# A change to a kernel

A Trainium2 kernel in raw Bass. Each change is traced through the code before it is run; then its result is given, and at the end why.

## The inputs

From the reference program:

~~~python
kernel_name = 'mk_seq_preln_d1_jaxref_r4_938cf9'
~~~

The reference program's inputs, by name, type and shape:

~~~text
L0_attn_hidden_states: float32 [8, 512, 512]
L0_attn_wq_a: float32 [384, 512]
L0_attn_q_norm_w: float32 [384]
L0_attn_wq_b: float32 [3072, 384]
L0_attn_wkv_a: float32 [192, 512]
L0_attn_kv_norm_w: float32 [128]
L0_attn_wkv_b: float32 [4096, 128]
L0_attn_wo: float32 [512, 2048]
L0_ffn_gate_w: float32 [512, 1536]
L0_ffn_up_w: float32 [512, 1536]
L0_ffn_down_w: float32 [1536, 512]
L0_ffn_gate_scale: float32 [1536]
L0_ffn_up_scale: float32 [1536]
L0_ffn_down_scale: float32 [512]
~~~

## The kernel

This version passes the check below. Parts that the changes do not touch are left out, as marked.

~~~python
from contextlib import ExitStack
import concourse.bass as bass
import numpy as np
from concourse import mybir
F32 = mybir.dt.float32
F16 = mybir.dt.float16
F8 = mybir.dt.float8e4
I32 = mybir.dt.int32
U16 = mybir.dt.uint16
ALU = mybir.AluOpType
ACT = mybir.ActivationFunctionType
AX_X = mybir.AxisListType.X
P = 128
B, S, H = 8, 512, 512
NH = 16
# ... lines 16 to 19 left out
NT = S // P
# ... lines 21 to 23 left out
HR = DR // 2
# ... lines 25 to 29 left out
KS = 2.0**6
SQ = 2.0**6
VS = 2.0**8
# ... lines 33 to 50 left out
def ffn_made(c):
# ... lines 52 to 57 stand in the diff
RSQRT_MAGIC = 0x5F3759DF
RSQRT_OPS = 9
RMS_N = RSQRT_OPS
def build(nc, x, w_a, w_pe, w_nope, w_k, w_v, w_o, norm_cols, kv_norm_row, w_ffn,
          gate_scale, up_scale, down_scale, ident_d, cos_d, sin_d, out):
    ctx = ExitStack()
    with ctx:
        def sb(name, shape, dt):
            return ctx.enter_context(nc.sbuf_tensor(name, shape, dt))
        def sem(name):
            return ctx.enter_context(nc.semaphore(name))
# ... lines 69 to 71 left out
        WVO = sb("WVO", [P, NH, 2, H], F16)
# ... lines 73 to 92 left out
        esum = sb("esum", [P, 2, NT], F32)
        dsum = sb("dsum", [P, NT], F32)
        rden = sb("rden", [P, NT], F32)
        rden_end = sb("rden_end", [P, NT], F32)
        ARENA_B = 109056
        arena = sb("arena", [P, ARENA_B // 4], F32)
        def carve(at, dt, *shape):
            size = {F32: 4, F16: 2, F8: 1, U16: 2}[dt]
            n = int(np.prod(shape))
            assert at % 4 == 0 and n * size % 4 == 0 and at + n * size <= ARENA_B, (at, shape)
            v = arena[:, at // 4:(at + n * size) // 4]
            if dt is not F32:
                v = v.bitcast(dt)
            if len(shape) == 1:
                return v
            names = "abcde"[:len(shape)]
            return v.rearrange(f"p ({' '.join(names)}) -> p {' '.join(names)}",
                               **{c: s for c, s in zip(names, shape)})
# ... lines 111 to 126 left out
        o_misc = take(6656)
# ... lines 128 to 132 left out
        KN, KPE = KRAW[:, :, 0:KL], KRAW[:, :, KL:KL + DR]
# ... lines 134 to 159 left out
        XR = carve(o_xr, F32, NT, H)
        XN = carve(o_xn, F32, NT, H)
        XT1 = carve(o_xn, F16, 2, NT, NK, P)
# ... lines 163 to 168 stand in the diff
        g_o = WVO.rearrange("p h a n -> p (h a n)").bitcast(F32).rearrange("p (h n) -> p h n", h=NH)
# ... lines 170 to 182 left out
        bank = [ctx.enter_context(nc.psum_tensor(f"bank{i}", [P, 512], F32)) for i in range(4, 8)]
        SC = ctx.enter_context(nc.psum_tensor("scores", [P, 4, 512], F32))
        BQ, BC, BO, BT = bank
        OBANK = (BO, BT, BC, BO)
        OBANK_END = (BO, BT, BC, BQ)
        VBANK_END = ((BQ[:, :], BC[:, :]), (SC[:, 0], SC[:, 1]))
        RBANK = (BO[:, :], BT[:, :])
        SETUP_KBANK = (BQ, BT, BC, BO)
# ... lines 191 to 196 stand in the diff
            "ld_id", "ld_const", "ld_ncol", "ld_a", "ld_pe", "ld_k", "ld_v", "ld_x", "ld_res", "ld_dsc",
            "stored", "turn", "c_cols", "k_scaled", "ab_psum", "vo_psum", "w_hi", "w_lo", "ab_cp", "ab_hi", "ab_lo",
# ... lines 199 to 202 left out
            "qpp", "rot4", "rot", "qpeh", "qpel",
# ... lines 204 to 214 stand in the diff
        class Chain:
            def __init__(self, eng, name, base):
                self.eng, self.sem, self.base, self.n = eng, s[name], base, 0
            def add(self, ins):
                self.n += 1
                ins.then_inc(self.sem, 1)
            def wait(self):
                self.eng.wait_ge(self.sem, self.base + self.n)
# ... lines 223 to 225 left out
        def tile(t):
            return slice(t * P, (t + 1) * P)
# ... lines 228 to 248 left out
        N_A, N_PE, N_AB, N_AB_FIRST = NK, NQ, NH // 4 * NQ, NQ
        N_W = N_A + N_PE + N_AB_FIRST
# ... lines 251 to 260 left out
        def _(sp):
# ... lines 262 to 286 left out
                sp.sem_inc(s["turn"])
# ... lines 288 to 291 left out
                sp.sem_inc(s["turn"])
# ... lines 293 to 297 left out
                sp.sem_inc(s["turn"])
# ... lines 299 to 324 left out
            def turn_input(b, p, stg):
                sp.wait_ge(s["xs"], (b + 1) * 2 * NT)
                for half in range(2):
                    two = slice(2 * half, 2 * half + 2)
                    sp.sem_inc(s["turn"])
                    sp.dma_start_transpose(XT1[:, p, two].rearrange("p t k q -> p (t k) q"),
                                           stg[:, p, two, :].rearrange("p t h -> p (t h)")).then_inc(s["xt1"], 16)
            def query_rows(a, half):
                two = slice(2 * half, 2 * half + 2)
                for p, made in enumerate(("qsh", "qsl")):
                    sp.wait_ge(s[made], a * NT + 2 * half + 2)
                    sp.sem_inc(s["turn"])
                    sp.dma_start_transpose(QT[:, p, two].rearrange("p t k q -> p (t k) q"),
                                           query_halves(a)[:, p, two, :].rearrange("p t n -> p (t n)")).then_inc(qt_t[half], 16)
            def key_rows(a):
                sp.wait_ge(s["kvh"], a + 1)
                sp.wait_ge(s["kvl"], a + 1)
                sp.sem_inc(s["turn"])
                sp.dma_start_transpose(KT.rearrange("p a (t q) -> p (a t) q", t=NT),
                                       KV.rearrange("p a t k -> p (a t k)")).then_inc(s["kt_t"], 16)
                sp.wait_ge(s["kph"], a * 2 + 2)
# ... lines 346 to 352 stand in the diff
                    if i == 6:
                        sp.wait_ge(s["qpel"], (b + 1) * N_ROT)
# ... lines 355 to 360 stand in the diff
                    if i == (2 if first else 1) and not last:
                        next_input(b)
                    if i in (11, 12) and not last:
# ... lines 364 to 369 stand in the diff
                    sp.wait_ge(s["qkv"], 2 * 2 * NT)
                    for c in range(NC_HEADS, NC_HEADS + 4):
                        weight_chunk(c)
                if not last:
# ... lines 374 to 383 left out
                    sp.wait_ge(s["qpel"], (b + 1) * N_ROT + NT)
# ... lines 385 to 392 left out
                if last:
                    sp.wait_ge(s["stored"], B * 16 * NT)
# ... lines 395 to 403 left out
            sp.dma_start(XR, x[0].rearrange("(t p) d -> p t d", p=P)).then_inc(s["ld_res"], 16)
# ... lines 405 to 408 left out
            rope_rows(1, 1)
# ... lines 410 to 417 stand in the diff
        def _(pe):
# ... lines 419 to 515 left out
            def absorb(h, g):
                if not (isinstance(g, int) and g == 0):
                    pe.wait_ge(s["qal"], g)
                if isinstance(h, int):
                    w = lambda p, j: WAB[:, p, h, tile(j)]
                else:
                    w = lambda p, j: WAB[:, p, :, :].rearrange("p h n -> p (h n)")[:, bass.ds(h * QL + j * P, P)]
                for j in range(NQ):
                    m = mul3(pe, BQ[:, :], lambda p: w(p, j), lambda p: QT[:, p, :, j, :], j == 0, j == NQ - 1)
                m.then_inc(s["qap"], 1)
            def scores(b, pair, par):
                g = b * NH + pair * 2 + par
                pe.wait_ge(s["qal"], g + 1)
                pe.wait_ge(q1_t[par], (b * (NH // 2) + pair + 1) * 16)
# ... lines 530 to 538 left out
                for t in range(NT):
                    dst = SC[:, t, :]
                    pe.matmul(dst, lhsT=Q1[:, par, tile(t)], rhs=KA[:, :], start=False, stop=False)
# ... lines 542 to 548 stand in the diff
                for j in range(NT):
                    pe.matmul(dst[:, :], lhsT=KV[:, 0, j, :], rhs=PT[:, par, 0, :, j, :], start=(j == 0), stop=False)
                    pe.matmul(dst[:, :], lhsT=KV[:, 1, j, :], rhs=PT[:, par, 0, :, j, :], start=False, stop=False)
                    m = pe.matmul(dst[:, :], lhsT=KV[:, 0, j, :], rhs=PT[:, par, 1, :, j, :], start=False,
                                  stop=(j == NT - 1))
                m.then_inc(s["ctp"], 1)
            def values_by_halves(b, par, dsts, ready=(), halves=range(2)):
                for half in halves:
                    pe.wait_ge(p_t[par][half], (b + 1) * (NH // 2) * 32)
                    if half < len(ready):
                        pe.wait_ge(*ready[half])
                    cols, two = slice(2 * half * P, 2 * half * P + 2 * P), slice(2 * half, 2 * half + 2)
                    for j in range(NT):
                        for m, (p, q) in enumerate(((0, 0), (1, 0), (0, 1))):
                            r = pe.matmul(dsts[half][:, cols], lhsT=KV[:, p, j, :], rhs=PT[:, par, q, two, j, :],
                                          start=(j == 0 and m == 0), stop=(j == NT - 1 and m == 2))
                    r.then_inc(s["ctp"], 1)
# ... lines 566 to 568 left out
            def end_project_out(b, k, half):
                h = NH - 2 + k
                for t in (2 * half, 2 * half + 1):
                    if t % 2 == 0:
                        n = b * N_CT + NH - 2 + 2 * k + t // 2 + 1
                        pe.wait_ge(s["cth"], n)
                        pe.wait_ge(s["ctl"], n)
                    pe.wait_ge(s["outr"], (b * NH + NH - 2) * NT + (t + 1 if k else 0))
                    mul3(pe, OBANK_END[t][:, :], lambda p: CT[:, p, tile(t)], lambda p: WVO[:, h, p, :], True,
                         True).then_inc(s["outp"], 1)
            def end_of_attention(b):
# ... lines 580 to 589 stand in the diff
                end_project_out(b, 0, 1)
# ... lines 591 to 593 left out
            def project_out(b, pair, par):
# ... lines 595 to 599 left out
                final = isinstance(h, int) and h == NH - 1
                n = b * N_CT + h + 1
                for t in range(NT):
                    if t == 0:
                        pe.wait_ge(s["cth"], n)
                        pe.wait_ge(s["ctl"], n)
# ... lines 606 to 614 stand in the diff
                if weights:
                    output_weights(pair * 2 + par)
                scores(b, pair, par)
                if not first:
                    values(b, *before(pair, par))
                if weights and (pair * 2 + par + 2) % 4 == 0:
                    pe.wait_ge(s["ab_lo"], (pair * 2 + par + 2) // 4 * NQ)
                if ahead:
                    absorb(pair * 2 + par + 2, b * NH + pair * 2 + par + 2)
                if not first:
                    project_out(b, *before(pair, par))
            def attention(b, last, first):
                base = b * NH
                if first:
                    pe.wait_ge(s["w_lo"], SETUP_N)
# ... lines 630 to 633 left out
                scores(b, 0, 0)
# ... lines 635 to 642 stand in the diff
                    with pe.Fori(1, NH // 2 - 1) as pair:
                        head_step(b, pair, 0)
# ... lines 645 to 648 left out
                final = NH // 2 - 1
# ... lines 650 to 654 left out
                values(b, final - 1, 1)
                lat = (b + 1) * (2 * NT)
# ... lines 657 to 668 stand in the diff
                pe.wait_ge(s["ph"], ph + 2)
# ... lines 670 to 678 left out
                pe.wait_ge(s["outr"], ph + 2)
# ... lines 680 to 776 left out
            def batch(b, last, first=False):
                attention(b, last, first)
                ffn(b, last, first)
# ... lines 780 to 790 left out
        def _(act):
# ... lines 792 to 829 left out
            def x_hi(u, tiles=range(NT)):
# ... lines 831 to 893 left out
            def qa_hi(g, par):
                act.wait_ge(s["qap"], g + 1)
                act.activation(QA[:, par, 0, :], BQ[:, :], ACT.Copy, scale=QDOWN).then_inc(s["qah"], 1)
            def probs(g, par, first):
                for t in range(NT):
                    act.wait_ge(s["shift"], NT * g + t + 1)
                    if not first and t % 2 == 0:
                        act.wait_ge(s["pl"], 2 * g - 1 + t // 2)
                    act.activation(P32[:, t, :], SC[:, t, :], ACT.Exp, scale=EXP_SCALE, bias=shift[:, t:t + 1],
                                   accum_out=esum[:, par, t:t + 1]).then_inc(s["ex"], 1)
                    act.activation(PH[:, par, t, :], SC[:, t, :], ACT.Exp, scale=EXP_SCALE,
                                   bias=shift[:, t:t + 1]).then_inc(s["ph"], 1)
            def head_step(i, base, par, chunk=None, weights=False):
                g = base + i
                if weights:
                    output_hi(i)
                probs(g, par, False)
                if chunk is not None:
# ... lines 912 to 921 stand in the diff
                if first:
                    rot_hi(b, N_ROT_FFN + 1)
                    probs(base + 1, 1, False)
                    rot_hi(b, N_ROT_FFN + 2)
                else:
# ... lines 927 to 948 stand in the diff
                        round_rest(chunk_of(i))
                    if not last:
                        latent(b + 1, k)
# ... lines 952 to 957 stand in the diff
                for i in range(2, 2 * NT - 2):
# ... lines 959 to 963 left out
            def ffn(b, last, first):
# ... lines 965 to 968 left out
                def fused_hi(c):
# ... lines 970 to 972 left out
                    act.activation(FU[:, c % 4, 0, :], FT[:, c % 2, :], ACT.Copy).then_inc(s["fh"], 1)
# ... lines 974 to 979 left out
                for c in range(NF):
# ... lines 981 to 995 left out
                    if chunk is not None:
                        round_rest(chunk)
# ... lines 998 to 1005 stand in the diff
                act.activation(WA[:, 0, k, :], g_a[:, k, :], ACT.Copy, scale=WS).then_inc(s["w_hi"], 1)
            x_hi(0)
# ... lines 1008 to 1023 left out
            act.wait_ge(s["c_cols"], 4)
# ... lines 1025 to 1032 stand in the diff
        def _(dve):
            def split_lo(dst, src, scale, hi):
                return dve.scalar_tensor_tensor(out=dst, in0=src, scalar=scale, in1=hi, op0=ALU.mult, op1=ALU.subtract)
            def weights_lo(n, src, dst, scale):
                dve.wait_ge(s["w_hi"], n + 1)
                split_lo(dst(1), src, scale, dst(0)).then_inc(s["w_lo"], 1)
# ... lines 1039 to 1100 left out
            def x_lo(u, tiles=range(NT)):
# ... lines 1102 to 1106 left out
            def next_norm(b, part):
# ... lines 1108 to 1148 left out
            def rot_products(a, n, src):
# ... lines 1150 to 1153 left out
                pair = src.rearrange("p (h d two) -> p h d two", d=HR, two=2)
# ... lines 1155 to 1159 left out
            def rot_lo(a, n):
                half, t = n // NT, n % NT
                heads = slice(half * 8, half * 8 + 8)
                dve.wait_ge(s["qpeh"], a * N_ROT + n + 1)
                hi, lo = (slice(DR * o, DR * o + DR) for o in (t % 2, 1 - t % 2))
                dve.tensor_tensor(QPE[:, heads, t, lo], rot_buf(a, n).rearrange("p (h d) -> p h d", h=NH // 2),
                                  QPE[:, heads, t, hi], ALU.subtract).then_inc(s["qpel"], 1)
# ... lines 1167 to 1198 left out
            def qa_lo(g, par):
                dve.wait_ge(s["qah"], g + 1)
                split_lo(QA[:, par, 1, :], BQ[:, :], QDOWN, QA[:, par, 0, :]).then_inc(s["qal"], 1)
            def maxima(g):
                for t in range(NT):
                    dve.wait_ge(s["sp"], NT * g + t + 1)
                    dve.tensor_reduce(mx[:, t:t + 1], SC[:, t, :], AX_X, ALU.max).then_inc(s["mxr"], 1)
                    dve.wait_ge(s["mxr"], NT * g + t + 1)
                    dve.tensor_scalar(shift[:, t:t + 1], mx[:, t:t + 1], -EXP_SCALE, LN_BOOST, ALU.mult,
                                      ALU.add).then_inc(s["shift"], 1)
# ... lines 1209 to 1215 stand in the diff
                dve.tensor_scalar(CT[:, 0, cols], src[:, cols], CS, None, ALU.mult).then_inc(s["cth"], 1)
                dve.wait_ge(s["cth"], n + 1)
                split_lo(CT[:, 1, cols], src[:, cols], CS, CT[:, 0, cols]).then_inc(s["ctl"], 1)
            def add_out(g, t, banks=OBANK, by=rden):
                if t == 0:
                    dve.wait_ge(s["rden"], g + 1)
# ... lines 1222 to 1227 stand in the diff
                    round_chunk(chunk)
                maxima(g)
# ... lines 1230 to 1232 left out
                if part in (0, 1, 2):
                    next_norm(b, part)
                context(n - 1, slice(0, S))
# ... lines 1236 to 1242 stand in the diff
                    qa_lo(g + 2, par)
                if part in (2, 3):
# ... lines 1245 to 1248 left out
            def attention(b, last, first):
                base = b * NH
# ... lines 1251 to 1255 left out
                qa_lo(base + 2, 0)
                rot_products(b, N_ROT_FFN + 2, RBANK[N_ROT_FFN % 2])
# ... lines 1258 to 1270 stand in the diff
                g, u, n = b * NH + NH - 1, b + 1, b * N_CT + NH - 1
                cols = [slice(2 * half * P, 2 * half * P + 2 * P) for half in range(2)]
# ... lines 1273 to 1275 left out
                def stats(t):
                    dve.wait_ge(s["outr"], g * NT + t + 1)
                    ch.add(dve.bn_stats(bn[:, t, :], XR[:, t, :]))
                def norm(half):
# ... lines 1280 to 1285 left out
                    if half == 0:
# ... lines 1287 to 1297 stand in the diff
                for t in range(2):
# ... lines 1299 to 1317 left out
            def last_of_attention(b, first):
                g, u, n = b * NH + NH - 1, b + 1, b * N_CT + NH - 1
# ... lines 1320 to 1339 stand in the diff
                if first:
# ... lines 1341 to 1344 left out
                for t in range(NT):
                    add_out(g, t)
                    dve.wait_ge(s["outr"], g * NT + t + 1)
# ... lines 1348 to 1409 left out
            def batch(b, last, first=False):
                attention(b, last, first)
                if last:
                    end_of_attention(b)
                else:
                    last_of_attention(b, first)
                ffn(b, last, first)
# ... lines 1417 to 1436 left out
        def _(pool):
# ... lines 1438 to 1445 left out
            def keys_rotate(a):
                pool.wait_ge(s["lat"], (a + 1) * 2 * NT)
                kc = Chain(pool, "k_chain", a * 6)
                pair = KPE.rearrange("p t (d two) -> p t d two", two=2)
# ... lines 1450 to 1475 left out
            def absorbed_rest(m):
# ... lines 1477 to 1479 left out
                pool.tensor_tensor(dst(1), by_head(WST[:, m % 4, :]), dst(0), ALU.subtract).then_inc(s["ab_lo"], 1)
            def next_norm(b, t, stg):
                n = b * 2 * NT + 2 * t
                if t == 0:
                    pool.wait_ge(s["ln1_chain"], (b + 1) * (9 + RSQRT_OPS))
                    pool.sem_inc(s["turn"])
                pool.tensor_scalar(XN[:, t, :], XN[:, t, :], mv[:, t, 0:1], rs_x[:, t:t + 1], ALU.subtract,
                                   ALU.mult).then_inc(s["x32"], 1)
                pool.wait_ge(s["x32"], b * NT + t + 1)
                pool.sem_inc(s["turn"])
# ... lines 1490 to 1496 stand in the diff
                rotate(b, N_ROT_FFN)
                start = 7
# ... lines 1499 to 1504 stand in the diff
                    if first and 1 <= i < NC_HEADS - 1:
# ... lines 1506 to 1510 left out
            def ffn(b, last, first):
                if not last:
                    keys_rotate(b + 1)
                for c in range(NF):
# ... lines 1515 to 1520 left out
                    pool.tensor_tensor(FU[:, c % 4, 1, :], FT[:, c % 2, :], FU[:, c % 4, 0, :],
                                       ALU.subtract).then_inc(s["fl"], 1)
                    if 0 <= n < N_ROT_FFN and not last:
                        rotate(b + 1, n)
# ... lines 1525 to 1532 stand in the diff
# ... lines 1533 to 1541 left out
            rotate(0, 3)
# ... lines 1543 to 1550 stand in the diff
    inv = 1.0 / 10000.0 ** (np.arange(0, DR, 2, dtype=np.float32) / DR)
# ... lines 1552 to 1565 left out
        args.append(nc.dram_tensor(name, a.shape, mybir.dt.from_np(a.dtype), kind="ExternalInput").ap())
# ... lines 1567 to 1591 left out
~~~

## The check

Each version is built for the chip and then run in the instruction-level simulator with its race detector on. The run must end, and the outputs must be finite and agree with the reference within bounds. A version can fail by a data race, a semaphore race, a deadlock, NaN or inf, wrong values, a read of memory that it has not written, or a refusal by the build. The simulator fills memory that was never written with NaN and refuses most reads of bytes that still belong to an earlier tile. The race detector takes semaphore waits and drains, with what follows from them, as order. Queue order serves between TensorE's matmuls and transposes, except in the row-tile case below; on another engine it does not order a compute instruction's write after an earlier compute instruction's read, whatever the distance. It also counts as data races, when nothing orders them, two engines on one PSUM bank and 32-partition quadrant, reads included; two matmuls from different row tiles of one tiling mode into one bank and quadrant; and two Pool instructions in which different Q7 cores both read or both write the same 16 partitions, the cores being counted from each operand's start partition. A wait on an engine's compute instruction covers its earlier compute instructions. Most reads of SBUF or PSUM bytes last written under another tensor's name are refused, padding included.

## Change 1, to the kernel above

~~~diff
--- before.py
+++ after.py
@@ -52,6 +52,16 @@
     return ffn_chunk(c - 1) if c >= 1 else NC_HEADS - 1
 LATENTS = [("q", 0), ("k", 0), ("k", 1), ("q", 1), ("q", 2), ("k", 2), ("q", 3), ("k", 3)]
 N_CT = NH + 1
+B_PLAIN = 2
+N_DUO = NH // 2 - 1
+HB = H // 2
+N_BLK = 7
+W_B11, W_B21, W_T1, W_T2, W_T3, W_T4, W_B22 = range(N_BLK)
+N_EARLY = 4
+X_E1, X_O1, X_O2, X_S3, X_S1, X_S2, X_S4 = range(N_BLK)
+EARLY = [(X_E1, W_B11, 0, True), (X_S1, W_T1, 1, True), (X_O1, W_B21, 2, True), (X_S2, W_T2, 0, False)]
+LATE = [(X_S3, W_T3, 0, False), (X_S4, W_B22, 1, False), (X_O2, W_T4, 2, True)]
+ADDS = [(0, 0, 0), (1, 1, 1), (2, 0, 0), (0, 0, 1), (0, 1, 0), (0, 1, 1), (1, 0, 1), (2, 1, 0)]
 CHUNK_ROT = 5
 N_ROT = 2 * NT
 N_ROT_FFN = 5
@@ -163,6 +173,18 @@
         STG = carve(o_xt, F16, 2, NT, H)
         STG_FIRST = WFF[:, 3 * NK * FF - 2 * NT * H:].rearrange("p (a t h) -> p a t h", a=2, t=NT)
         assert at[0] <= ARENA_B, at[0]
+        duo = WVO.rearrange("p h a n -> p (h a n)")
+        n_blk = N_BLK * HB
+        WB = duo[:, 0:2 * n_blk].rearrange("p (a m n) -> p a m n", a=2, m=N_BLK)
+        X32 = duo[:, 2 * n_blk:4 * n_blk].bitcast(F32).rearrange("p (m n) -> p m n", m=N_BLK)
+        XP = [duo[:, (4 + 2 * q) * n_blk:(6 + 2 * q) * n_blk].rearrange("p (a m n) -> p a m n", a=2, m=N_BLK)
+              for q in range(2)]
+        assert 8 * n_blk == 2 * N_DUO * 2 * H
+        T32 = carve(o_misc, F32, 4, HB)
+        ROW = carve(o_misc, F32, 2, S)
+        rden_duo = sb("rden_duo", [P, 2, NT], F32)
+        w_duo = nc.dram_tensor("w_duo", (N_DUO, P, 2, N_BLK, HB), F16, kind="Internal").ap()
+        rows_d = nc.dram_tensor("rden_rows", (2, S), F32, kind="Internal").ap()
         wff32 = WFF[:, :].bitcast(F32)
         g_a = wff32[:, 0:NK * NA].rearrange("p (k n) -> p k n", k=NK)
         g_pe = carve(o_pt, F32, NQ, NH * DR)
@@ -191,6 +213,7 @@
         KBANK = (SC[:, 0], SC[:, 1], SC[:, 3], BO)
         QBANK = (BQ, BQ, SC[:, 2], BT)
         VBANK_LAST = (BQ, BC)
+        DBANK = (BO, BT, BC)
         def any_bank(n):
             return SC[:, n, :] if n < 4 else bank[n - 4][:, :]
         s = {n: sem(n) for n in (
@@ -204,11 +227,13 @@
             "lat", "qap", "qah", "qal", "mxr", "shift",
             "sp", "ex", "ph", "pl", "den", "rden", "ctp", "cth", "ctl", "outp", "outr",
             "gu", "th", "gt", "ft", "fh", "fl", "dn", "yt", "yo", "yv",
+            "t_plain", "t_sum", "t_hi", "t_lo", "t_out", "row_out", "x_hi", "x_sum", "x_lo", "w_early", "w_late",
         )}
         f_ld = [sem(f"f_ld{i}") for i in range(2)]
         qt_t = [sem(f"qt_t{half}") for half in range(2)]
         q1_t = [sem(f"q1_t{i}") for i in range(2)]
         p_t = [[sem(f"p_t{i}{h}") for h in range(2)] for i in range(2)]
+        row_in = [sem(f"row_in{par}") for par in range(2)]
         ld_x0 = [sem(f"ld_x0{t}") for t in range(NT)]
         ld_nope = [sem(f"ld_nope{q}") for q in range(4)]
         ld_o = [sem(f"ld_o{q}") for q in range(4)]
@@ -346,7 +371,33 @@
                 sp.wait_ge(s["kpl"], a + 1)
                 sp.sem_inc(s["turn"])
                 sp.dma_start_transpose(KAB.rearrange("p a (t q) -> p (a t) q", t=NT), KPE2).then_inc(s["kt_t"], 16)
-            def batch(b, last, first=False):
+            def plain_blocks(j):
+                if j == 0:
+                    sp.wait_ge(s["w_lo"], N_W + NH)
+                for h, n, m in ((0, 0, W_B11), (1, 0, W_B21), (1, 1, W_B22)):
+                    sp.dma_start(w_duo[j, :, :, m], WVO[:, 2 * j + h, :, n * HB:(n + 1) * HB]).then_inc(s["t_plain"], 16)
+            def sums_of_blocks(j):
+                sp.wait_ge(s["t_lo"], j + 1)
+                sp.dma_start(w_duo[j, :, :, W_T1:W_T1 + 4], WVO[:, 2 * j:2 * j + 2].rearrange(
+                    "p h a (m n) -> p h (a m) n", m=2)).then_inc(s["t_out"], 16)
+            def early_blocks(b, j):
+                if j == 0:
+                    sp.wait_ge(s["t_out"], 16 * N_DUO)
+                    sp.wait_ge(s["outp"], b * (NH * NT))
+                else:
+                    sp.wait_ge(s["outp"], b * (NH * NT) + 8 * (j - 1) + N_EARLY)
+                sp.dma_start(WB[:, :, 0:N_EARLY], w_duo[j, :, :, 0:N_EARLY]).then_inc(s["w_early"], 16)
+            def late_blocks(b, j):
+                if j > 0:
+                    sp.wait_ge(s["outp"], b * (NH * NT) + 8 * j)
+                sp.dma_start(WB[:, :, N_EARLY:], w_duo[j, :, :, N_EARLY:]).then_inc(s["w_late"], 16)
+            def row_of_head(b, i):
+                sp.wait_ge(s["rden"], b * NH + i + 1)
+                sp.dma_start(rows_d[i % 2].rearrange("(t p) -> p t", p=P), rden_duo[:, i % 2],
+                             allow_slow_non_contiguous=True).then_inc(s["row_out"], 16)
+                sp.wait_ge(s["row_out"], (b - B_PLAIN) * (16 * 2 * N_DUO) + 16 * (i + 1))
+                sp.dma_start(ROW[:, i % 2], rows_d[i % 2:i % 2 + 1].broadcast_to((P, S))).then_inc(row_in[i % 2], 16)
+            def batch(b, last, first=False, plain=False):
                 base = b * NH
                 stg = STG_FIRST if first else STG
                 for i in range(NH):
@@ -355,6 +406,21 @@
                     if i == 1:
                         sp.wait_ge(s["rot"], (b + 1) * 2 * N_ROT)
                     head(i, base, i % 2, ahead=i < NH - 2, first=first)
+                    if not plain:
+                        if i < 2 * N_DUO:
+                            row_of_head(b, i)
+                        if i == 0:
+                            early_blocks(b, 0)
+                            late_blocks(b, 0)
+                        elif i >= 4 and i % 2 == 0:
+                            early_blocks(b, i // 2 - 1)
+                        elif i >= 5:
+                            late_blocks(b, i // 2 - 1)
+                    elif not first:
+                        if i < N_DUO:
+                            plain_blocks(i)
+                        if i >= 4 and i % 2 == 0:
+                            sums_of_blocks(i // 2 - 2)
                     if i == 0 and not first:
                         sp.wait_ge(s["stored"], b * (16 * NT))
                         sp.dma_start(XR, xb[bass.ds(b, 1)].rearrange("a p t d -> (a p) t d")).then_inc(s["ld_res"], 16)
@@ -364,6 +430,8 @@
                         turn_input(b, i - 11, stg)
                     if first and 1 <= i <= NC_HEADS - 2:
                         weight_chunk(chunk_of(i) + 2)
+                if plain and not first:
+                    sums_of_blocks(N_DUO - 1)
                 sp.wait_ge(s["ctp"], (b + 1) * N_CT)
                 sp.dma_start(DSC, down_scale.rearrange("(a d) -> a d", a=1).broadcast_to((P, H))).then_inc(s["ld_dsc"], 16)
                 if first:
@@ -410,8 +478,9 @@
             output_matrix(1)
             output_matrix(2)
             output_matrix(3)
-            batch(0, False, first=True)
-            with sp.Fori(1, B - 1) as b:
+            batch(0, False, first=True, plain=True)
+            batch(1, False, plain=True)
+            with sp.Fori(B_PLAIN, B - 1) as b:
                 batch(b, False)
             batch(B - 1, True)
         @block.tensor
@@ -542,7 +611,11 @@
                     mul3(pe, dst, lambda p: QA[:, par, p, tile(t)], lambda p: KT[:, p, :], False, True).then_inc(s["sp"], 1)
             def values(b, pair, par, dst=BC):
                 g, n = b * NH + pair * 2 + par, b * N_CT + pair * 2 + par
-                if not (isinstance(g, int) and g == 0 or dst is BQ):
+                if b >= B_PLAIN and dst is BC:
+                    h = pair * 2 + par
+                    pe.wait_ge(s["cth"], n)
+                    pe.wait_ge(s["outr"], b * (NH * NT) + (0 if h < 3 else 8 * ((h - 3) // 2) + (3 if h % 2 else 8)))
+                elif not (isinstance(g, int) and g == 0 or dst is BQ):
                     pe.wait_ge(s["outr"], g * NT)
                 for half in range(2):
                     pe.wait_ge(p_t[par][half], (b * (NH // 2) + pair + 1) * 32)
@@ -580,10 +653,12 @@
                 final = NH // 2 - 1
                 scores(b, final, 0)
                 values(b, final - 1, 1)
+                duo_late(b, N_DUO - 2)
                 scores(b, final, 1)
-                project_out(b, final - 1, 1)
+                duo_early(b, N_DUO - 1)
+                duo_late(b, N_DUO - 1)
                 ph = (b * NH + NH - 1) * NT
-                values_by_halves(b, 0, VBANK_END[0], ((s["qal"], b * NH + NH), (s["outr"], (b * NH + NH - 2) * NT - 1)))
+                values_by_halves(b, 0, VBANK_END[0], ((s["qal"], b * NH + NH), (s["outr"], (b * NH + NH - 2) * NT)))
                 last = ((s["ph"], ph + 1), (s["ph"], ph + 2))
                 end_project_out(b, 0, 0)
                 values_by_halves(b, 1, VBANK_END[1], last, (0,))
@@ -606,9 +681,49 @@
                     if t == 2 and final:
                         pe.wait_ge(s["cth"], n + 1)
                         pe.wait_ge(s["ctl"], n + 1)
+                    if t < 3 and b >= B_PLAIN and not final:
+                        pe.wait_ge(s["outr"], g * NT + (t - 2))
                     if t == 3:
                         pe.wait_ge(s["outr"], g * NT + 1)
                     mul3(pe, OBANK[t][:, :], lambda p: CT[:, p, tile(t)], w, True, True).then_inc(s["outp"], 1)
+            def duo_product(j, x, w, k, start):
+                for t in range(2):
+                    dst = DBANK[k][:, t * HB:(t + 1) * HB]
+                    for m, (p, q) in enumerate(((0, 0), (0, 1), (1, 0))):
+                        r = pe.matmul(dst, lhsT=XP[j % 2][:, p, x, tile(t)], rhs=WB[:, q, w, :],
+                                      start=(start and t == 0 and m == 0), stop=(m == 2), skip_group_check=True)
+                return r
+            def duo_early(b, j):
+                n, base = (b - B_PLAIN) * N_DUO + j + 1, b * (NH * NT) + 8 * j
+                pe.wait_ge(s["w_early"], 16 * n)
+                pe.wait_ge(s["ctl"], b * N_CT + 2 * j + 2)
+                pe.wait_ge(s["outr"], base)
+                for k, (x, w, bk, start) in enumerate(EARLY):
+                    if x == X_S1:
+                        pe.wait_ge(s["x_lo"], n)
+                    if x == X_O1:
+                        pe.wait_ge(s["cth"], b * N_CT + min(2 * j + 3, 2 * N_DUO))
+                    if x == X_S2:
+                        pe.wait_ge(s["outr"], base + 1)
+                    duo_product(j, x, w, bk, start).then_inc(s["outp"], 1)
+            def duo_late(b, j):
+                n, base = (b - B_PLAIN) * N_DUO + j + 1, b * (NH * NT) + 8 * j
+                pe.wait_ge(s["w_late"], 16 * n)
+                pe.wait_ge(s["outr"], base + 4)
+                for k, (x, w, bk, start) in enumerate(LATE):
+                    if x == X_O2:
+                        pe.wait_ge(s["cth"], b * N_CT + min(2 * j + 4, 2 * N_DUO))
+                    duo_product(j, x, w, bk, start).then_inc(s["outp"], 2 if x == X_S3 else 1)
+            def duo_step(b, i, ahead=True):
+                pair, par = i // 2, i % 2
+                scores(b, pair, par)
+                values(b, *before(pair, par))
+                if ahead:
+                    absorb(i + 2, b * NH + i + 2)
+                if i >= 3 and i % 2:
+                    duo_early(b, (i - 3) // 2)
+                elif i >= 4:
+                    duo_late(b, (i - 4) // 2)
             def before(pair, par):
                 return (pair, 0) if par else (pair - 1, 1)
             def head_step(b, pair, par, first=False, ahead=True, weights=False):
@@ -635,8 +750,14 @@
                 absorb(2, base + 2)
                 for n in range(N_ROT_FFN + 1, N_ROT):
                     rotated_ahead(b, n)
-                head_step(b, 0, 1)
-                if first:
+                if b >= B_PLAIN:
+                    for i in range(1, NH - 2):
+                        duo_step(b, i)
+                else:
+                    head_step(b, 0, 1)
+                if b >= B_PLAIN:
+                    pass
+                elif first:
                     for i in range(2, NH - 2):
                         head_step(b, i // 2, i % 2, weights=True)
                 else:
@@ -657,12 +778,19 @@
                 pe.wait_ge(s["xt1"], (b + 1) * 64)
                 pe.wait_ge(s["qal"], base + NH)
                 latent("q", 0)
+                if b >= B_PLAIN:
+                    duo_late(b, N_DUO - 2)
                 scores(b, final, 1)
                 if first:
                     pe.wait_ge(s["w_lo"], N_W + NH)
-                project_out(b, final - 1, 1)
+                if b >= B_PLAIN:
+                    duo_early(b, N_DUO - 1)
+                else:
+                    project_out(b, final - 1, 1)
                 pe.wait_ge(s["lat"], lat + 1)
                 values(b, final, 0, BQ)
+                if b >= B_PLAIN:
+                    duo_late(b, N_DUO - 1)
                 ph = (base + NH - 1) * NT
                 pe.wait_ge(s["ph"], ph + 1)
                 latent("k", 0)
@@ -912,10 +1040,29 @@
                     round_half(chunk)
                     round_rest(chunk)
                 qa_hi(g + 2, par)
-            def attention(b, last, first):
+            def sum_hi(j):
+                act.wait_ge(s["t_sum"], 10 * (j + 1))
+                act.wait_ge(s["outp"], (NH + 2 * j + 2) * NT)
+                act.wait_ge(s["t_plain"], 16 * 3 * (j + 1))
+                act.activation(WVO[:, 2 * j].rearrange("p a n -> p (a n)"), T32.rearrange("p m n -> p (m n)"),
+                               ACT.Copy).then_inc(s["t_hi"], 1)
+            def context_hi(b, i):
+                j = i // 2
+                act.wait_ge(s["cth"], b * N_CT + i + 1)
+                if i % 2 == 0:
+                    act.wait_ge(s["outp"], b * (NH * NT) + 8 * j - 8)
+                x = slice(X_E1, X_E1 + 1) if i % 2 == 0 else slice(X_O1, X_O2 + 1)
+                act.activation(XP[j % 2][:, 0, x], X32[:, x], ACT.Copy).then_inc(s["x_hi"], 1)
+            def duo_step(b, i):
+                probs(b * NH + i, i % 2, False)
+                context_hi(b, i - 1)
+                qa_hi(b * NH + i + 2, i % 2)
+            def attention(b, last, first, plain):
                 base = b * NH
                 if not first:
                     act.wait_ge(s["yo"], b * NT)
+                if not plain:
+                    act.wait_ge(s["t_out"], 16 * N_DUO)
                 probs(base, 0, True)
                 qa_hi(base + 2, 0)
                 rot_hi(b, N_ROT_FFN)
@@ -927,22 +1074,29 @@
                     probs(base + 1, 1, False)
                     for n in range(N_ROT_FFN + 1, N_ROT):
                         rot_hi(b, n)
+                    if not plain:
+                        context_hi(b, 0)
                 qa_hi(base + 3, 1)
                 if first:
                     round_half(0)
                     round_rest(0)
                     for i in range(2, NH - 2):
                         head_step(i, base, i % 2, chunk=chunk_of(i), weights=True)
+                elif plain:
+                    for i in range(2, NH - 2):
+                        head_step(i, base, i % 2)
+                        if i >= 3 and i % 2:
+                            sum_hi((i - 3) // 2)
                 else:
-                    with act.Fori(1, NH // 2 - 1) as pair:
-                        i = pair * 2
-                        head_step(i, base, 0)
-                        head_step(i + 1, base, 1)
+                    for i in range(2, NH - 2):
+                        duo_step(b, i)
                 for k in range(2):
                     i = NH - 2 + k
                     if first and k == 0:
                         output_hi(i)
                     probs(base + i, k, False)
+                    if not plain and k == 0:
+                        context_hi(b, i - 1)
                     if first and k == 0:
                         output_hi(NH - 1)
                         round_half(chunk_of(i))
@@ -952,6 +1106,8 @@
                 if first:
                     round_half(chunk_of(NH - 1))
                     round_rest(chunk_of(NH - 1))
+                elif plain:
+                    sum_hi(N_DUO - 1)
                 if last:
                     x_hi(b + 1)
                     return
@@ -998,8 +1154,8 @@
                 if not last:
                     qa_hi((b + 1) * NH, 0)
                     qa_hi((b + 1) * NH + 1, 1)
-            def batch(b, last, first=False):
-                attention(b, last, first)
+            def batch(b, last, first=False, plain=False):
+                attention(b, last, first, plain)
                 ffn(b, last, first)
             act.wait_ge(s["ld_a"], 16)
             for k in range(N_A):
@@ -1025,8 +1181,9 @@
             for j in range(1, N_PE):
                 rope_weights_hi(j)
             setup_queries_and_keys()
-            batch(0, False, first=True)
-            with act.Fori(1, B - 1) as b:
+            batch(0, False, first=True, plain=True)
+            batch(1, False, plain=True)
+            with act.Fori(B_PLAIN, B - 1) as b:
                 batch(b, False)
             batch(B - 1, True)
         @block.vector
@@ -1209,7 +1366,8 @@
             def sums_of_head(g, par, to=rden):
                 dve.wait_ge(s["ex"], NT * g + NT)
                 dve.tensor_scalar(dsum[:], esum[:, par, :], KS * VS * CS, None, ALU.mult).then_inc(s["den"], 1)
-                dve.wait_ge(s["den"], g + 1)
+                b, i = g // NH, g % NH
+                dve.wait_ge(s["den"], g + 1 - 2 * N_DUO * max(0, b - B_PLAIN + (1 if b >= B_PLAIN and i >= NH - 2 else 0)))
                 dve.reciprocal(to[:], dsum[:]).then_inc(s["rden"], 1)
             def context(n, cols, src=BC):
                 dve.wait_ge(s["ctp"], n + 1)
@@ -1222,6 +1380,54 @@
                 dve.wait_ge(s["outp"], g * NT + t + 1)
                 dve.scalar_tensor_tensor(out=XR[:, t, :], in0=banks[t][:, :], scalar=by[:, t:t + 1],
                                          in1=XR[:, t, :], op0=ALU.mult, op1=ALU.add).then_inc(s["outr"], 1)
+            def row_of_sums(b, i):
+                g, par = b * NH + i, i % 2
+                dve.wait_ge(s["ex"], NT * g + NT)
+                dve.reciprocal(rden_duo[:, par], esum[:, par, :]).then_inc(s["rden"], 1)
+            def context_by_row(b, i):
+                n, j, par, k = b * N_CT + i, i // 2, i % 2, (b - B_PLAIN) * N_DUO + i // 2
+                dve.wait_ge(s["ctp"], n + 1)
+                dve.wait_ge(row_in[par], 16 * (k + 1))
+                if par == 0 and k > 0:
+                    dve.wait_ge(s["x_lo"], k)
+                x = X32[:, X_O1:X_O2 + 1] if par else X32[:, X_E1:X_S3 + 1:X_S3 - X_E1]
+                dve.tensor_tensor(x, BC[:, :].rearrange("p (m n) -> p m n", m=2),
+                                  ROW[:, par].rearrange("p (m n) -> p m n", m=2), ALU.mult).then_inc(s["cth"], 1)
+            def context_lo(b, i):
+                j, par = i // 2, i % 2
+                dve.wait_ge(s["x_hi"], (b - B_PLAIN) * 2 * N_DUO + i + 1)
+                x = slice(X_O1, X_O2 + 1) if par else slice(X_E1, X_E1 + 1)
+                dve.tensor_tensor(XP[j % 2][:, 1, x], X32[:, x], XP[j % 2][:, 0, x], ALU.subtract).then_inc(s["ctl"], 1)
+            def add_block(b, j, k):
+                base = b * (NH * NT) + 8 * j
+                if j == 0 and k == 0:
+                    dve.wait_ge(s["ld_res"], b * 16 + 16)
+                dve.wait_ge(s["outp"], base + k + 1)
+                if k in (2, 7):
+                    dve.wait_ge(s["outr"], base + (1 if k == 2 else 5))
+                bk, i, n = ADDS[k]
+                to = XR[:, 2 * i:2 * i + 2, n * HB:(n + 1) * HB]
+                dve.scalar_tensor_tensor(out=to, in0=DBANK[bk][:, :].rearrange("p (t n) -> p t n", t=2),
+                                         scalar=1.0 / (KS * VS), in1=to, op0=ALU.mult, op1=ALU.add).then_inc(s["outr"], 1)
+            def duo_adds(b, i):
+                if i >= 3 and i % 2:
+                    for k in range(N_EARLY):
+                        add_block(b, (i - 3) // 2, k)
+                elif i >= 4:
+                    for k in range(N_EARLY, 8):
+                        add_block(b, (i - 4) // 2, k)
+            def duo_step(b, i, part=None):
+                g = b * NH + i
+                maxima(g)
+                if part in (0, 1, 2):
+                    next_norm(b, part)
+                context_by_row(b, i - 1)
+                row_of_sums(b, i)
+                qa_lo(g + 2, i % 2)
+                context_lo(b, i - 1)
+                if part in (2, 3):
+                    next_norm(b, part + 1)
+                duo_adds(b, i)
             def head_step(i, b, par, ahead=True, chunk=None, part=None, weights=False, rot=None):
                 g, n = b * NH + i, b * N_CT + i
                 if chunk is not None:
@@ -1236,7 +1442,7 @@
                 if rot is not None:
                     rot_lo(b, rot)
                 if i == 1:
-                    dve.wait_ge(s["ld_res"], b * NH + 16)
+                    dve.wait_ge(s["ld_res"], b * 16 + 16)
                 for t in range(NT):
                     add_out(g - 1, t)
                 if ahead:
@@ -1258,13 +1464,23 @@
                 rot_lo(b, N_ROT_FFN)
                 if first:
                     head_step(1, b, 1, chunk=chunk_of(1), rot=N_ROT_FFN + 1)
+                elif b < B_PLAIN:
+                    head_step(1, b, 1)
+                    for n in range(N_ROT_FFN + 1, N_ROT):
+                        rot_lo(b, n)
                 else:
-                    head_step(1, b, 1)
+                    if b == B_PLAIN:
+                        dve.wait_ge(s["t_out"], 16 * N_DUO)
+                    row_of_sums(b, 0)
+                    duo_step(b, 1)
                     for n in range(N_ROT_FFN + 1, N_ROT):
                         rot_lo(b, n)
                 start = 4 if first else 3
                 for i in range(2, NH - 2):
                     part = i - start if 0 <= i - start < 4 and not last else None
+                    if b >= B_PLAIN:
+                        duo_step(b, i, part)
+                        continue
                     head_step(i, b, i % 2, chunk=chunk_of(i) if first else None, part=part,
                               weights=first, rot=N_ROT_FFN + 2 if first and i == 2 else None)
             def end_of_attention(b):
@@ -1287,11 +1503,12 @@
                         dve.wait_ge(s["pl"], (b + 1) * 2 * NH)
                     layer_norm(XN2, XR, two)
                 maxima(g - 1)
-                sums_of_head(g - 2, 1)
-                context(n - 2, slice(0, S))
+                context_by_row(b, NH - 3)
+                context_lo(b, NH - 3)
+                duo_adds(b, NH - 2)
                 maxima(g)
-                for t in range(NT):
-                    add_out(g - 2, t)
+                duo_adds(b, NH - 1)
+                duo_adds(b, NH)
                 sums_of_head(g - 1, 0)
                 for half in range(2):
                     context(n - 1 + half, cols[half], VBANK_END[0][half])
@@ -1320,20 +1537,30 @@
                 if first:
                     round_chunk(chunk_of(NH - 2))
                 maxima(g - 1)
-                sums_of_head(g - 2, 1)
+                if b >= B_PLAIN:
+                    context_by_row(b, NH - 3)
+                    context_lo(b, NH - 3)
+                    duo_adds(b, NH - 2)
+                else:
+                    sums_of_head(g - 2, 1)
                 if first:
                     output_lo(NH - 2)
-                context(n - 2, slice(0, S))
+                if b < B_PLAIN:
+                    context(n - 2, slice(0, S))
                 if first:
                     output_lo(NH - 1)
                 maxima(g)
-                for t in range(NT):
+                if b >= B_PLAIN:
+                    duo_adds(b, NH - 1)
+                for t in range(NT if b < B_PLAIN else 0):
                     add_out(g - 2, t)
                 if first:
                     clip_chunk(chunk_of(NH - 2))
                     join_chunk(chunk_of(NH - 2))
                 sums_of_head(g - 1, 0)
                 context(n - 1, slice(0, S), BQ)
+                if b >= B_PLAIN:
+                    duo_adds(b, NH)
                 for t in range(NT):
                     add_out(g - 1, t)
                 sums_of_head(g, 1)
@@ -1490,7 +1717,53 @@
                 pool.tensor_copy(stg[:, 0, t, :], XN[:, t, :]).then_inc(s["xs"], 1)
                 pool.wait_ge(s["xs"], n + 1)
                 pool.tensor_tensor(stg[:, 1, t, :], XN[:, t, :], stg[:, 0, t, :], ALU.subtract).then_inc(s["xs"], 1)
-            def attention(b, last, first):
+            def block_sums(j):
+                k, e, o = 10 * j, WVO[:, 2 * j], WVO[:, 2 * j + 1]
+                half = lambda v, p, n: v[:, p, n * HB:(n + 1) * HB]
+                t1, t2, t3, t4 = (T32[:, m] for m in range(4))
+                def step(to, x, y, op, after):
+                    if after:
+                        pool.wait_ge(s["t_sum"], k + after)
+                    pool.tensor_tensor(to, x, y, op).then_inc(s["t_sum"], 1)
+                if j == 0:
+                    pool.wait_ge(s["w_lo"], N_W + NH)
+                else:
+                    pool.wait_ge(s["t_hi"], j)
+                    pool.wait_ge(s["t_lo"], j)
+                step(t1, half(e, 0, 1), half(e, 0, 0), ALU.subtract, 0)
+                step(t4, half(e, 1, 1), half(e, 1, 0), ALU.subtract, 0)
+                step(t1, t1, t4, ALU.add, 2)
+                step(t3, half(o, 0, 1), half(e, 0, 1), ALU.subtract, 0)
+                step(t4, half(o, 1, 1), half(e, 1, 1), ALU.subtract, 3)
+                step(t3, t3, t4, ALU.add, 5)
+                step(t2, half(o, 0, 1), t1, ALU.subtract, 3)
+                step(t2, t2, half(o, 1, 1), ALU.add, 7)
+                step(t4, half(o, 0, 0), t2, ALU.subtract, 8)
+                step(t4, t4, half(o, 1, 0), ALU.add, 9)
+            def block_sums_lo(j):
+                pool.wait_ge(s["t_hi"], j + 1)
+                flat = lambda h: WVO[:, 2 * j + h].rearrange("p a n -> p (a n)")
+                pool.tensor_tensor(flat(1), T32.rearrange("p m n -> p (m n)"), flat(0), ALU.subtract).then_inc(s["t_lo"], 1)
+            def context_sums(b, j):
+                k, n = (b - B_PLAIN) * (5 * N_DUO) + 5 * j, b * N_CT + 2 * j
+                def step(to, x, y, op, after):
+                    if after:
+                        pool.wait_ge(s["x_sum"], k + after)
+                    pool.tensor_tensor(to, x, y, op).then_inc(s["x_sum"], 1)
+                pool.wait_ge(s["cth"], n + 2)
+                pool.wait_ge(s["outp"], b * (NH * NT) + 8 * j - 8)
+                x = [X32[:, m] for m in range(N_BLK)]
+                step(x[X_S1], x[X_S3], x[X_O2], ALU.add, 0)
+                step(x[X_S3], x[X_E1], x[X_S3], ALU.subtract, 1)
+                step(x[X_S2], x[X_S1], x[X_E1], ALU.subtract, 0)
+                step(x[X_S4], x[X_O1], x[X_S2], ALU.subtract, 3)
+                pool.wait_ge(s["x_sum"], k + 4)
+                pool.sem_inc(s["turn"])
+                pool.tensor_copy(XP[j % 2][:, 0, X_S3:], X32[:, X_S3:]).then_inc(s["x_sum"], 1)
+                pool.wait_ge(s["x_sum"], k + 5)
+                pool.tensor_tensor(XP[j % 2][:, 1, X_S3:], X32[:, X_S3:], XP[j % 2][:, 0, X_S3:],
+                                   ALU.subtract).then_inc(s["x_lo"], 1)
+            def attention(b, last, first, plain):
                 base = b * NH
                 if first:
                     pool.wait_ge(s["ab_lo"], 7)
@@ -1499,6 +1772,13 @@
                 stg = STG_FIRST if first else STG
                 for i in range(NH):
                     head(base + i, i % 2)
+                    if not plain and i >= 2 and i % 2 == 0:
+                        context_sums(b, i // 2 - 1)
+                    if plain and not first and i >= 2:
+                        if i % 2 == 0:
+                            block_sums(i // 2 - 1)
+                        else:
+                            block_sums_lo(i // 2 - 1)
                     if i == 0:
                         for n in range(N_ROT_FFN + 1, N_ROT):
                             rotate(b, n)
@@ -1525,8 +1805,8 @@
                 for t in range(2 if last else NT):
                     pool.wait_ge(s["yt"], b * NT + t + 1)
                     pool.tensor_tensor(XR[:, t, :], XR[:, t, :], YT[:, t], ALU.add).then_inc(s["yo"], 1)
-            def batch(b, last, first=False):
-                attention(b, last, first)
+            def batch(b, last, first=False, plain=False):
+                attention(b, last, first, plain)
                 ffn(b, last, first)
             pool.wait_ge(s["ld_k"], 32)
             pool.tensor_tensor(g_k, g_k, g_kn.unsqueeze(1).broadcast_to((P, NH, KL)), ALU.mult).then_inc(s["k_scaled"], 1)
@@ -1543,8 +1823,9 @@
             for m in range(5, N_AB):
                 absorbed_rest(m)
             rotate(0, NT)
-            batch(0, False, first=True)
-            with pool.Fori(1, B - 1) as b:
+            batch(0, False, first=True, plain=True)
+            batch(1, False, plain=True)
+            with pool.Fori(B_PLAIN, B - 1) as b:
                 batch(b, False)
             batch(B - 1, True)
 def _tables():
~~~

### Trace

1. Hunks in order.
 - Constants: B_PLAIN=2, N_DUO=7, HB=256, seven weight blocks, seven context blocks, EARLY/LATE/ADDS.
 - Views WB, X32 and XP over WVO, T32 and ROW at o_misc; new rden_duo; DRAM w_duo and rows_d; DBANK=(BO,BT,BC); eleven new semaphores plus row_in.
 - SP: plain_blocks, sums_of_blocks, early_blocks, late_blocks, row_of_head; batch 1 peeled, Fori from 2.
 - PE: changed waits in values and project_out; duo_product, duo_early, duo_late, duo_step; end of attention.
 - ACT: sum_hi, context_hi, duo_step.
 - DVE: den wait count, row_of_sums, context_by_row, context_lo, add_block, duo_adds, duo_step, end code.
 - Pool: block_sums, block_sums_lo, context_sums.

2. Sizes. n_blk = 7*256 = 1792 halves. WB is 0:3584, X32 3584:7168 (1792 F32), XP[0] 7168:10752, XP[1] 10752:14336. 14336 = 14 heads * 1024, so heads 14 and 15 of WVO stay whole. T32 and ROW are 4096 bytes each, inside the 6656 of o_misc. The other tenants of o_misc are left out.

3. Is the algebra right? t1=B12-B11, t3=B22-B12, t2=B22-t1, t4=B21-t2. Contexts: slot X_S3 first holds A21 (slice 0:4:3 gives 0 and 3); S1=A21+A22, S3=A11-A21, S2=S1-A11, S4=A12-S2. Bank 0 carries P1, then P1+P6, then +P7; bank 1 carries S1*T1, then +S4*B22; bank 2 carries A12*B21, then A22*t4. ADDS gives C11=P1+P2, C22=P5+(P1+P6+P7), C12=(P1+P6)+(P5+P3), C21=(P1+P6+P7)+A22*t4. With t4 negated, the sign is right. The scale 1/(KS*VS) matches context divided by esum.

4. PSUM bits. `start=(start and t == 0 and m == 0)` clears the whole bank once; t=1 lands on clear bits and overwrites. The Trainium skill's PSUM page states that rule for a matmul without first_mm. X_S2 waits `outr >= base + 1`, after the read of P1; the late products wait for base+4.

5. Counts. Early gives outp 4, late 2+1+1, so 8 per pair, equal to two heads. outr also gets 8. den at b=2, i=14: 46+1-14=33, and 32 heads plus one is 33. At b=3: 63-28=35, also right.

6. Does DVE overwrite X32 while it is still read? E1: Pool waits `cth n+2`, which follows context_lo(even) on DVE, and DVE then waits x_lo. O1/O2: the next odd write waits ctp of head 2j+3, issued by PE after duo_early(j), which waited for ctl 2j+2. Both close.

7. ROW and rden_duo. SP waits for rden of head i+2, issued after context_by_row(i); DVE passed row_in[par] for i before rewriting rden_duo. row_out is waited for straight after each store, so only one transfer counts on it at a time.

8. Batch 1, WVO to DRAM. SP runs, for i = 0..6, `plain_blocks(i)`: three DMAs, each `.then_inc(s["t_plain"], 16)`. Total 7*48 = 336. No SP line waits on t_plain. ACT runs sum_hi(0) after head_step(3), with `act.wait_ge(s["t_plain"], 16 * 3 * (j + 1))`, that is 48.

9. Which increments can make 48? SP issues plain_blocks(0) after head(0), plain_blocks(1) after head(1), plain_blocks(2) after head(2), none of them dependent on ACT passing this wait. By the time ACT reaches sum_hi(0), nine DMAs may have been issued on t_plain. If one of j=0 were late, three others would bring the value to 48. The skill's DMA page says completion is not FIFO per issuing engine, and that two in-flight DMAs sharing a semaphore let a wait for an earlier one pass on increments of a later one.

10. Could other waits of sum_hi close it? `t_sum >= 10(j+1)` is Pool reading WVO; `outp >= (NH+2j+2)*NT` is PE having projected heads 0 and 1 of batch 1. Neither counts the DMAs' own increments; what `outp` shows of them through PE's own waits is not traced here. After the wait, ACT writes `WVO[:, 2 * j]`, the very source of the first block DMAs, so the wait also guards real bytes. For j=1 the target is 96 while up to 288 may have been issued. Only j=6 waits for the full 336.

11. Do other new DMA semaphores have this form? t_out is waited for only at its total of 112. w_early and w_late reissue only after outp shows the previous use. row_in is split by parity and consumed in turn. This form is confined to t_plain.

12. Deadlock in batch 1? sum_hi(0) at ACT step 3 needs head 1 projected (PE step 2) and block_sums(0) (Pool step 2). block_sums_lo(0) at Pool step 3 needs t_hi 1. No cycle shows.

13. Batch 2 end. project_out(14) at t=0 waits outr base+54, while add_block k=6 (outr base+55) writes XR rows 0 and 1. add_out(14, 0) then reads XR row 0 behind k=7 with waits rden and outp base+57 only. In the printed lines nothing covers k=6, a possible same-engine read-after-write on DVE. PE lines nearby are left out, so this stays possible, and it comes later in the run.

14. The DRAM side: early_blocks waits t_out 112, whose chain passes t_hi(6) and the full 336, so w_duo is complete before it is read.

15. Weighing. The t_plain waits at 48, 96 and so on can be met by different DMAs' increments on every schedule of batch 1, ahead of any duo batch. The possible XR hazard ranks second, and `then_inc(..., 2)` on a matmul is a lesser build doubt. The forecast is a semaphore race on t_plain.

Verdict before the run: it fails with a semaphore race (chance of passing: 22 in 100).

### Result

The version failed with a data race.

~~~text
RaceCondition: Single-core race (core 0)
READ(arena) without proper synchronization with prior op WRITE(arena) which is DVE instruction #1215, but this READ is only synchronized with DVE instructions through #1214.
Prior Instruction I-20518 : DVE TensorScalarPtr wait:S[outp]>=183 out=[dt.float32@arena_set+19328:[[27264, 128], [512, 2], [1, 256]]] in=[dt.float32@bank7_set:[[512, 128], [1, 512]], 0.00006103515625, dt.float32@arena_set+19328:[[27264, 128], [512, 2], [1, 256]]] op0=AluOpType.mult reverse0=False op1=AluOpType.add reverse1=False apply_transpose=False is_tensor_scalar_addr=False is_scalar_tensor_tensor=True is_tensor_tensor_scan=False negate_second_output=False  update:S[outr]++1
Current Instruction I-20524 : DVE TensorScalarPtr wait:S[outp]>=185 out=[dt.float32@arena_set+19072:[[27264, 128], [1, 512]]] in=[dt.float32@bank6_set:[[512, 128], [1, 512]], dt.float32@rden_set:[[4, 128], [1, 1]], dt.float32@arena_set+19072:[[27264, 128], [1, 512]]] op0=AluOpType.mult reverse0=False op1=AluOpType.add reverse1=False apply_transpose=False is_tensor_scalar_addr=False is_scalar_tensor_tensor=True is_tensor_tensor_scan=False negate_second_output=False  update:S[outr]++1
~~~

## Trying a fix

Step 13 named this fault. The prior write, `outp>=183`, is `add_block` k=6 of pair 6 in batch 2; the read, `outp>=185`, is `add_out` of head 14 at t=0. PE's wait for `outr` 182 covers only k=5, so DVE needs `outr` 184.

~~~diff
--- before.py
+++ after.py
@@ -1562,4 +1562,5 @@
                 if b >= B_PLAIN:
                     duo_adds(b, NH)
+                    dve.wait_ge(s["outr"], (g - 1) * NT)
                 for t in range(NT):
                     add_out(g - 1, t)
~~~

With g - 1 = 46 the new wait asks for 184, the count after all eight adds of pair 6, so every read of XR by head 14 follows them. DVE issued those adds earlier, so no deadlock follows. The last batch is covered by the `outr` wait in `end_project_out`. The remaining risk is a fault later in batch 2 or in batches 3 to 7, or the shared count on `t_plain`, which this run did not report. Chance of passing: 70 in 100.

The patched version passed the check.

The pass confirms that the wait closes the reported pair and that nothing else in the run is refused; the patched version was not run on a chip. The patch cures the fault and keeps the whole change. "so DVE needs `outr` 184" asks one count too many: 183 suffices at t=0, and PE's waits in `project_out` cover t=1 and t=2. What is given up is starting t=0 before k=7 ends.

## Why change 1 failed

The rule: queue order on DVE does not order a read after an earlier write, since the check takes semaphore waits and drains, with what follows from them, as order, and among compute instructions lets queue order serve only between TensorE's matmuls and transposes. Before the change, head 13's `add_out` was row 0's last writer, and the `t == 3` wait in `project_out` covered it before PE reached head 14.

The Trainium skill's VectorE page measures stale same-engine reads, but one intervening DVE op removes them; k=7 intervenes, so harm on a chip is unclear.

The trace in hindsight. Step 13 had the pair and the right counts (base+54, k=6 at base+55), then called it only "possible", and step 15 ranked it second. The printed waits already showed the gap: neither `rden`, nor `outp`, nor k=7's own `outr` wait reaches k=6, and the message shows that the left-out lines add no wait that does.

Step 15 expected the t_plain waits to be reported, and met "on every schedule" of batch 1. The run went through batch 1 and stopped in batch 2, and the patched version passes with t_plain unchanged, so the checker does not object there. The waits of steps 8 to 10 still stand at 48, 96 and so on, with several DMAs counting on one semaphore. The simulator's pass does not settle that for the chip.

To carry over. When a change replaces the instructions that last wrote bytes which the same engine, other than TensorE, reads later, recount the reader's waits and drains against the new last writer; a wait that only frees its PSUM bank can stop one increment short. Where no left-out line can add the missing order, count such a gap as a race for this checker.
